# A change to a kernel

A Trainium2 kernel in Tile. Each change is traced through the code before it is run; then its result is given, and at the end why.

## The inputs

From the reference program:

~~~python
kernel_name = 'mk_conv_attn_hybrid_d2_conv_nhwc128_b553b7'
def setup_inputs(seed: int = 0):
    np.random.seed(seed)
    _w = jnp.asarray
    def _rec_inputs():
        import jax
        import jax.numpy as jnp
        _gk = jax.random.key(seed)
        x = 7.22e-05 + 1 * jax.random.normal(jax.random.fold_in(_gk, 1), (16, 64, 64, 128), jnp.float32)
        return x
    x = _rec_inputs()
    def _L0_conv_setup():
        import jax, jax.numpy as jnp
        import numpy as np
        from jax import lax
        B, H, W_DIM, C = (16, 64, 64, 128)
        KH, KW = (3, 3)
        key = jax.random.key(seed)
        k1, k2 = jax.random.split(key)
        x = jax.random.normal(k1, (B, H, W_DIM, C), dtype=jnp.float32)
        W = jax.random.normal(k2, (KH, KW, C, 2 * C), dtype=jnp.float32) * 0.05
        b = jnp.zeros((2 * C,), dtype=jnp.float32)
        return {'x': x, 'W': W, 'b': b}
    _L0_conv_all = _L0_conv_setup()
    _L0_conv_in = {k: v for k, v in _L0_conv_all.items() if k in ('W', 'b', )}
    del _L0_conv_all
    def _L1_attn_setup():
        import jax, jax.numpy as jnp
        import numpy as np
        DIM = 128
        NUM_HEADS = 8
        key = jax.random.key(seed)
        ks = jax.random.split(key, 5)
        B, L, C = (4, 16384, DIM)
        x = jax.random.normal(ks[0], (B, L, C), dtype=jnp.float32)
        w_qkv = jax.random.normal(ks[1], (C, 3 * C), dtype=jnp.float32) * C ** (-0.5)
        b_qkv = jax.random.normal(ks[2], (3 * C,), dtype=jnp.float32) * 0.02
        w_proj = jax.random.normal(ks[3], (C, C), dtype=jnp.float32) * C ** (-0.5)
        b_proj = jax.random.normal(ks[4], (C,), dtype=jnp.float32) * 0.02
        return {'x': x, 'w_qkv': w_qkv, 'b_qkv': b_qkv, 'w_proj': w_proj, 'b_proj': b_proj}
    _L1_attn_all = _L1_attn_setup()
    _L1_attn_in = {k: v for k, v in _L1_attn_all.items() if k in ('w_qkv', 'b_qkv', 'w_proj', 'b_proj', )}
    del _L1_attn_all
    def _L1_ffn_setup():
        import jax, jax.numpy as jnp
        import numpy as np
        B, S, D, E, H, O, K = (512, 2048, 128, 64, 512, 128, 8)
        key = jax.random.key(seed)
        k0, k1, k2, k3 = jax.random.split(key, 4)
        x = jax.random.normal(k0, (B, S, D), dtype=jnp.float32)
        gate_w = jax.random.normal(k1, (E, D), dtype=jnp.float32) * (1.0 / np.sqrt(D))
        gate_b = jnp.zeros((E,), dtype=jnp.float32)
        weight1 = jax.random.uniform(k2, (E, D + 1, H), dtype=jnp.float32, minval=-1.0, maxval=1.0) * (1.0 / np.sqrt(D + 1))
        weight2 = jax.random.uniform(k3, (E, H + 1, O), dtype=jnp.float32, minval=-1.0, maxval=1.0) * (1.0 / np.sqrt(H + 1))
        return {'x': x, 'gate_w': gate_w, 'gate_b': gate_b, 'weight1': weight1, 'weight2': weight2}
    _L1_ffn_all = _L1_ffn_setup()
    _L1_ffn_in = {k: v for k, v in _L1_ffn_all.items() if k in ('gate_w', 'gate_b', 'weight1', 'weight2', )}
    del _L1_ffn_all
    return {
        "x": x,
        "L0_conv_W": _L0_conv_in["W"],
        "L0_conv_b": _L0_conv_in["b"],
        "L1_attn_w_qkv": _L1_attn_in["w_qkv"],
        "L1_attn_b_qkv": _L1_attn_in["b_qkv"],
        "L1_attn_w_proj": _L1_attn_in["w_proj"],
        "L1_attn_b_proj": _L1_attn_in["b_proj"],
        "L1_ffn_gate_w": _L1_ffn_in["gate_w"],
        "L1_ffn_gate_b": _L1_ffn_in["gate_b"],
        "L1_ffn_weight1": _L1_ffn_in["weight1"],
        "L1_ffn_weight2": _L1_ffn_in["weight2"],
    }
~~~

## The kernel

This version passes the check below. Parts that the changes do not touch are left out, as marked.

~~~python
from contextlib import ExitStack
import concourse.bass as bass
import concourse.tile as tile
from concourse import mybir
from concourse.bass import ds
from concourse.masks import make_identity
from concourse._compat import with_exitstack
F32 = mybir.dt.float32
BF16 = mybir.dt.bfloat16
I32 = mybir.dt.int32
AF = mybir.ActivationFunctionType
ALU = mybir.AluOpType
AX = mybir.AxisListType
PSUM = bass.MemoryType.PSUM
DRAM = bass.MemoryType.DRAM
P = 128
B, IMG, C = 16, 64, 128
NPIX = IMG * IMG
NCH = 8
SW = IMG // NCH
CHW = NPIX // NCH
NA = CHW // P
HEADS, HD = 8, 16
E, FF = 64, 512
NH = NA * HEADS
STEPS = 32
SLOTS = NCH * STEPS
WIN = 32
REACH = 12.0
NSEG = (IMG // 2 + int(REACH)) * SW
SEG0 = CHW - NSEG
GN_EPS, LN_EPS = 1e-5, 1e-5
EG = 4
TAIL_AT = [93, 102, 118, 123]
PREP_AT = [134, 136, 138, 150, 152, 154, 157, 159]
HUGE = -3.0e38
def bcast(ap, axis, n):
    shape = list(ap.shape)
    return ap.unsqueeze(axis).to_broadcast(shape[:axis] + [n] + shape[axis:])
def at_image(ap, b):
    return ap[b : b + 1] if isinstance(b, int) else ap[ds(b, 1)]
def window(k):
    return min(max(SW * k - int(REACH), 0), IMG - WIN)
@with_exitstack
def conv_attn_moe_kernel(
    ctx: ExitStack,
    tc: tile.TileContext,
    x: bass.AP,
# ... lines 49 to 59 left out
):
    nc = tc.nc
    dram = ctx.enter_context(tc.tile_pool(name="dram", bufs=1, space=DRAM))
    t2_d = dram.tile([B, NPIX, C], F32, name="t2_d")
    wt_d = dram.tile([B, E, NPIX], F32, name="wt_d")
    oe_d = dram.tile([B, E, C], F32, name="oe_d")
    const = ctx.enter_context(tc.tile_pool(name="const", bufs=1))
    pooled = const.tile([P, E, B], F32, name="pooled")
    ones = const.tile([P, B], F32, name="ones")
# ... lines 69 to 76 left out
class Plan:
    def __init__(self):
        self.slots = {}
    def add(self, slot, fn):
        self.slots.setdefault(slot, []).append(fn)
    def emit(self, slot):
        for fn in self.slots.get(slot, ()):
            fn()
    def emit_all(self):
        for slot in sorted(self.slots):
            self.emit(slot)
    def take(self, other, lo, hi, shift):
        for slot in sorted(other.slots):
            if lo <= slot < hi:
                for fn in other.slots[slot]:
                    self.add(slot + shift, fn)
class Images:
    def __init__(self, ctx, tc, x, conv_w, conv_b, w_qkv, b_qkv, w_proj, b_proj, gate_w, gate_b,
                 dram, t2_d, wt_d, pooled):
        self.tc, self.nc, self.x = tc, tc.nc, x
        self.t2_d, self.wt_d, self.pooled = t2_d, wt_d, pooled
        nc = tc.nc
        self.xn_d = dram.tile([C, IMG, IMG], F32, name="xn_d")
        self.xin_d = dram.tile([B, NCH, P, NA * C], F32, name="xin_d")
        self.pc_d = dram.tile([C, 3, CHW], BF16, name="pc_d")
        self.cc_d = dram.tile([2, C, CHW], F32, name="cc_d")
        self.cp = cp = ctx.enter_context(tc.tile_pool(name="imgc", bufs=1))
        self.hat = ctx.enter_context(tc.tile_pool(name="hat", bufs=1))
        self.prp = ctx.enter_context(tc.tile_pool(name="prp", bufs=7))
        self.sm = ctx.enter_context(tc.tile_pool(name="sm", bufs=2))
        self.ps_r = ctx.enter_context(tc.tile_pool(name="ps_r", bufs=1, space=PSUM))
        self.ps_y = ctx.enter_context(tc.tile_pool(name="ps_y", bufs=4, space=PSUM))
        self.ps_b = ctx.enter_context(tc.tile_pool(name="ps_b", bufs=1, space=PSUM))
        ps_a = ctx.enter_context(tc.tile_pool(name="ps_a", bufs=1, space=PSUM))
        self.acc = ps_a.tile([P, CHW], F32, name="acc")
        def keep(shape, name, dtype=F32):
            return cp.tile(shape, dtype, name=name)
        self.ident = ident = keep([P, P], "ident")
        make_identity(nc, ident)
        self.big = keep([P, NPIX], "big")
        self.wconv = wconv = keep([P, 9, 2, C], "wconv")
        wraw = self.big[:, : 9 * 2 * C].rearrange("p (t o) -> p t o", t=9)
        nc.sync.dma_start(wraw, conv_w.rearrange("kh kw c o -> c (kh kw) o"))
        for s in range(2):
            nc.vector.tensor_copy(wconv[:, :, s, :], wraw[:, :, s::2])
        self.cb = keep([P, 2], "cb")
        nc.sync.dma_start(self.cb, conv_b.rearrange("(c s) -> c s", s=2))
        self.wqkv = keep([P, 3 * C], "wqkv")
        nc.sync.dma_start(self.wqkv, w_qkv)
        self.bqkv = keep([P, 3, C], "bqkv")
        nc.sync.dma_start(self.bqkv, b_qkv.rearrange("(s c) -> s c", s=3).partition_broadcast(P))
        self.wproj = keep([P, C], "wproj")
        nc.sync.dma_start(self.wproj, w_proj)
        self.bproj = keep([P, C], "bproj")
        nc.sync.dma_start(self.bproj, b_proj.partition_broadcast(P))
        graw = keep([E, C], "graw")
        nc.sync.dma_start(graw, gate_w)
        self.gb = keep([E, 1], "gb")
        nc.sync.dma_start(self.gb, gate_b.unsqueeze(1))
        self.gate = keep([P, E], "gate")
        gps = self.bank("gps")[:, :E]
        nc.tensor.transpose(gps, graw, ident[:E, :E])
        nc.vector.tensor_copy(self.gate, gps)
        self.half = keep([P, NA], "half")
        nc.vector.memset(self.half, -0.5)
        self.one = keep([P, 1], "one")
        nc.vector.memset(self.one, 1.0)
        grp = keep([P, 32], "grp")
        nc.vector.tensor_reduce(grp, ident.rearrange("p (g k) -> p g k", k=4), AX.X, ALU.add)
# ... lines 146 to 187 left out
        for k in range(NCH):
            nc.vector.tensor_scalar(
                self.cbi[:, k : k + 1], jcol, float(window(k)), None, ALU.add)
        for q in range(4):
            ps = slice(32 * q, 32 * (q + 1))
# ... lines 193 to 197 left out
        nc.vector.tensor_scalar(self.cbi, self.cbi, -1.0, 1.0, ALU.mult, ALU.add)
        self.parts = [keep([P, 4, CHW], f"parts{i}", BF16) for i in range(2)]
        for t in self.parts:
            nc.vector.memset(t, 1.0)
        self.red = [keep([P, 8, 32], f"red{o}") for o in range(2)]
        for o in range(2):
            nc.vector.memset(self.red[o], 0.0)
            rflat = self.red[o].rearrange("p t m -> p (t m)")
            for u in range(4):
                nc.vector.memset(
                    rflat[32 * u : 32 * (u + 1), 16 * (u // 2) + (u % 2 ^ o) :: 34], 1.0)
        self.xr = [keep([P, 8, IMG], f"xr{t}") for t in range(8)]
        self.pad = pad = keep([P, IMG + 2, IMG + 2], "pad")
        nc.gpsimd.memset(pad[:, 0, :], 0.0)
        nc.gpsimd.memset(pad[:, IMG + 1, :], 0.0)
        nc.gpsimd.memset(pad[:, 1 : IMG + 1, 0], 0.0)
        nc.gpsimd.memset(pad[:, 1 : IMG + 1, IMG + 1], 0.0)
        self.cd = keep([P, 2, CHW], "cd")
        self.pc = keep([P, 3, CHW], "pc", BF16)
        self.far = keep([P, 2 * NCH], "far")
        self.farthest = keep([P, 1], "farthest")
# ... lines 219 to 223 left out
        self.t1 = [keep([P, NA, C], f"t1{i}") for i in range(2)]
        self.tr = [keep([P, CHW], f"tr{i}") for i in range(2)]
        self.xln = keep([P, NA, C], "xln")
        self.mv = keep([P, NA, 2], "mv")
# ... lines 228 to 241 left out
    def bank(self, name):
        return self.ps_b.tile([P, 512], F32, name=name, tag="b")
    def prep(self, b, turns, slot, norm_slot):
        nc, plan, st = self.nc, Plan(), {}
        xt = at_image(self.x, b).rearrange("b r w c -> (b r w) c").rearrange(
            "(t a p) c -> t p a c", a=NA, p=P)
        def load(t):
            nc.sync.dma_start(self.xl[:, t % 2], xt[t])
        def turn(t):
            st["ps"] = self.bank("xps")
            for a in range(NA):
                nc.tensor.transpose(
                    st["ps"][:, P * a : P * (a + 1)], self.xl[:, t % 2, a, :], self.ident)
        def stats(t):
            v = self.big[:, CHW * t : CHW * (t + 1)]
            nc.scalar.copy(v, st["ps"])
            nc.vector.bn_stats(self.gst[:, t, :], v)
        for t, at in enumerate(turns):
            plan.add(at - 3, lambda t=t: load(t))
            plan.add(at + 0.5, lambda t=t: turn(t))
            plan.add(at + 1, lambda t=t: stats(t))
        gmv = self.gmv
        def group1():
            nc.vector.bn_aggr(gmv[:, 0:2], self.gst)
        def group2():
            st["ps"] = self.bank("gps")
            nc.tensor.matmul(st["ps"][:, 0:2], self.avg, gmv[:, 0:2], start=True, stop=True)
        def group3():
            nc.vector.tensor_copy(gmv[:, 2:4], st["ps"][:, 0:2])
            nc.vector.tensor_tensor(gmv[:, 0:1], gmv[:, 0:1], gmv[:, 2:3], ALU.subtract)
            nc.vector.tensor_tensor(gmv[:, 1:2], gmv[:, 0:1], gmv[:, 0:1], ALU.mult)
        def group4():
            st["ps"] = self.bank("gps")
            nc.tensor.matmul(st["ps"][:, 0:1], self.avg, gmv[:, 1:2], start=True, stop=True)
        def group5():
            nc.vector.scalar_tensor_tensor(
                gmv[:, 3:4], st["ps"][:, 0:1], GN_EPS, gmv[:, 3:4], ALU.add, ALU.add
            )
            nc.gpsimd.tensor_tensor(gmv[:, 3:4], gmv[:, 3:4], self.half[:, 0:1], ALU.pow)
        for i, fn in enumerate((group1, group2, group3, group4, group5)):
            plan.add(slot + i + 0.5 * (i % 2), fn)
        def normalize(t):
            nc.vector.tensor_scalar(
                self.pad[:, 1 + 8 * t : 9 + 8 * t, 1 : 1 + IMG],
                self.big[:, CHW * t : CHW * (t + 1)].rearrange("p (i j) -> p i j", j=IMG),
                gmv[:, 2:3], gmv[:, 3:4], ALU.subtract, ALU.mult,
            )
# ... lines 289 to 291 left out
        def along(s):
            if s == 0:
                nc.vector.tensor_tensor(
                    big[:, :, : mid - 1], pin[:, :, : mid - 1], pin[:, :, 1:mid], ALU.subtract)
                nc.scalar.copy(big[:, :, mid - 1 : mid + 1], pin[:, :, mid - 1 : mid + 1])
            else:
                nc.vector.tensor_tensor(
                    big[:, :, mid + 1 :], pin[:, :, mid + 1 :], pin[:, :, mid : IMG - 1],
                    ALU.subtract)
        def down(r):
            st = self.xl[:, r % 2].rearrange("p a c -> p (a c)").rearrange(
                "p (i j) -> p i j", j=IMG)
            lo, hi = 8 * r, 8 * (r + 1)
            if r == 3:
                nc.vector.tensor_tensor(
                    st[:, :7], big[:, lo : hi - 1], big[:, lo + 1 : hi], ALU.subtract)
                nc.scalar.copy(st[:, 7], big[:, hi - 1])
            elif r == 4:
                nc.vector.tensor_tensor(
                    st[:, 1:], big[:, lo + 1 : hi], big[:, lo : hi - 1], ALU.subtract)
                nc.scalar.copy(st[:, 0], big[:, lo])
            else:
                d = 1 if r < 4 else -1
                nc.vector.tensor_tensor(
                    st, big[:, lo:hi], big[:, lo + d : hi + d], ALU.subtract)
            nc.sync.dma_start(self.xn_d[:, lo:hi, :], st)
        for t in range(NCH):
            plan.add(norm_slot + t // 2, lambda t=t: normalize(t))
            plan.add(norm_slot + 6 + 2 * t, lambda t=t: down(t))
        for s in range(2):
            plan.add(norm_slot + 4 + s, lambda s=s: along(s))
        return plan
    def load_rows(self, t):
        src = self.xn_d.rearrange("(m t h) (s i) j -> t s h i m j", t=8, h=2, s=2)
        for q in range(4):
            self.nc.sync.dma_start(
                self.xr[t][32 * q : 32 * (q + 1)], src[t, q // 2, q % 2])
    def conv(self, k, slot):
        nc, plan, st = self.nc, Plan(), {}
        par, col = divmod(k, 4)
        def tap(s, t):
            if t == 0:
                st["ps"] = self.bank("cps")
            kh, kw = divmod(t, 3)
            nc.tensor.matmul(
                st["ps"], self.wconv[:, t, s, :],
                self.pad[:, kh + par : kh + par + 63 : 2, kw + 16 * col : kw + 16 * col + 16],
                start=(t == 0), stop=(t == 8),
            )
        def coords(s):
            ps, hs = st["ps"], slice(256 * s, 256 * (s + 1))
            off = ps.rearrange("p (r w t) -> p t r w", w=SW, t=2)
            cd = self.cd[:, :, hs].rearrange("p t (r w) -> p t r w", w=SW)
            cb = self.cb[:, s : s + 1]
            nc.vector.scalar_tensor_tensor(
                cd[:, 0], off[:, 0], cb, bcast(self.iot[:, 32 * s : 32 * (s + 1)], 2, SW),
                ALU.add, ALU.add,
            )
            nc.vector.scalar_tensor_tensor(
                cd[:, 1], off[:, 1], cb, bcast(self.iot[:, SW * k : SW * (k + 1)], 1, 32),
                ALU.add, ALU.add,
            )
            nc.vector.tensor_reduce(
                self.far[:, 2 * k + s : 2 * k + s + 1], ps, AX.X, ALU.max,
                apply_absolute_value=True,
            )
        def clip():
            nc.vector.tensor_scalar(self.cd, self.cd, 0.0, float(IMG - 1), ALU.max, ALU.min)
            nc.scalar.copy(self.pc[:, 0], self.cd[:, 0])
            nc.sync.dma_start(self.cc_d[k % 2], self.cd[:, 1])
        def part2():
            nc.vector.tensor_tensor(
                self.cd[:, 0], self.cd[:, 0], self.pc[:, 0], ALU.subtract)
            nc.scalar.copy(self.pc[:, 1], self.cd[:, 0])
        def part3():
            nc.vector.tensor_tensor(
                self.pc[:, 2], self.cd[:, 0], self.pc[:, 1], ALU.subtract)
        def spread():
            nc.sync.dma_start(self.pc_d, self.pc)
            src = self.pc_d.rearrange("(m a c) p n -> a p c m n", m=4, a=2)
            for a in range(2):
                for t in range(3):
                    at = 64 * a + 16 * t
                    nc.sync.dma_start(self.parts[k % 2][at : at + 16], src[a, t])
        for s, at in enumerate((range(5), range(12, 17))):
            for t in range(9):
                plan.add(slot + at[t // 2] + 0.5, lambda s=s, t=t: tap(s, t))
            plan.add(slot + at[-1] + 1, lambda s=s: coords(s))
        for i, fn in enumerate((clip, part2, part3, spread)):
            plan.add(slot + 18 + 2 * i, fn)
        return plan
    def reach(self):
        nc = self.nc
        far = self.sm.tile([P, 1], F32, name="most")
        nc.vector.tensor_reduce(far, self.far, AX.X, ALU.max)
        nc.vector.tensor_tensor(self.farthest, self.farthest, far, ALU.max)
    def sample(self, plan, after):
        nc = self.nc
        rows, cols, prods, ys = {}, {}, {}, {}
        behind = {}
        def load_cols(q):
            k, s = divmod(2 * q, STEPS)
            t, m = divmod(s, 4)
            cols[q] = self.hat.tile([P, 2, CHW], F32, name="chat", bufs=5)
            for u in range(4):
                a, h = u // 2, u % 2
                r0 = 32 * m + 16 * a + 2 * t + h
                step = 32 + (h ^ 1) - h
                nc.sync.dma_start(
                    cols[q][32 * u : 32 * (u + 1)],
                    self.cc_d[k % 2][r0 : r0 + step + 1 : step].partition_broadcast(32),
                )
        def ramp_cols(q):
            k = 2 * q // STEPS
            nc.scalar.activation(
                cols[q], cols[q], AF.Relu, bias=self.cbi[:, k : k + 1],
                scale=self.csc[:, k : k + 1])
        def ramp_rows(i):
            k, s = divmod(i, STEPS)
            t, m = divmod(s, 4)
            parts = self.parts[k % 2]
            ps = self.ps_r.tile([P, 2, 512], F32, name="rps", tag="r")
            for a in range(2):
                for sg in range(2):
                    nc.tensor.matmul(
                        ps[64 * sg : 64 * (sg + 1), a, :NSEG],
                        self.sel[64 * a : 64 * (a + 1), t, sg].rearrange("p h i -> p (h i)"),
                        parts[64 * a : 64 * (a + 1), m, SEG0 * sg : SEG0 * sg + NSEG],
                        start=True, stop=True,
                    )
            rows[i] = self.hat.tile([P, 2, NSEG], F32, name="rhat", bufs=6)
            if m == 2:
                nc.vector.tensor_scalar(rows[i], ps[:, :, :NSEG], 0.0, 1.0, ALU.max, ALU.min)
            else:
                ramp = nc.scalar.activation(
                    rows[i], ps[:, :, :NSEG], AF.Relu, bias=self.one, scale=-1.0)
                nc.scalar.activation(
                    rows[i], rows[i], AF.Relu, bias=self.one, scale=-1.0)
                if i == 4:
                    behind[0] = behind[1] = ramp.ins.name
        def product(j):
            prods[j] = self.prp.tile([P, CHW], F32, name="prod")
            prod = nc.vector.scalar_tensor_tensor(
                prods[j], cols[j // 2][:, j % 2, :], 1.0, ys.pop(j), ALU.min, ALU.mult)
            behind[j + 2] = prod.ins.name
            if j % 2 == 1:
                cols.pop(j // 2)
        def upper(j):
            ys[j] = self.ps_y.tile([P, CHW], F32, name="yps", tag="y")
            half(j, 0, 0, NSEG)
        def half(j, s, lo, hi):
            k, sj = divmod(j, STEPS)
            t, m = divmod(sj, 4)
            for u in range(4):
                a, h = u // 2, u % 2
                g, v = 32 * (2 * s + h), 32 * (2 * a + (h ^ m % 2))
                mm = nc.tensor.matmul(
                    ys[j][v : v + 32, lo:hi],
                    self.xr[t][g : g + 32, 2 * m + a, window(k) : window(k) + WIN],
                    rows[j][g : g + 32, a, lo - SEG0 * s : hi - SEG0 * s],
                    start=(s == 0), stop=(hi == CHW),
                )
                if s == 1:
                    self.tc.add_manual_dep(
                        mm.ins, behind[j],
                        mybir.DependencyInfo(
                            mybir.DependencyClass.Sync, mybir.DependencyReason.DATA),
                        reason="one row group at a time in a bank",
                    )
        pairs = SLOTS // 2
        for p in range(pairs + 3):
            for q in (0, 1) if p == 0 else (p + 1,):
                if q < pairs:
                    load_cols(q)
            for e in range(2):
                i, j = 2 * p + e, 2 * p - 6 + e
                if 0 <= j:
                    product(j)
                if i < SLOTS:
                    ramp_rows(i)
                plan.emit(i)
                plan.emit(i + 0.5)
                after(i - 1)
            if 0 <= p - 2 < pairs:
                ramp_cols(p - 2)
            lower = [j for j in (2 * p - 4, 2 * p - 3) if 0 <= j < SLOTS]
            for j in (2 * p - 2, 2 * p - 1):
                if 0 <= j < SLOTS:
                    upper(j)
            for lo, hi in ((SEG0, NSEG), (NSEG, CHW)):
                for j in lower:
                    half(j, 1, lo, hi)
            for j in lower:
                rows.pop(j)
            if p >= 4 and p % 2 == 0:
                j = 2 * p - 8
                t = j % STEPS // 4
                for m in range(4):
                    nc.tensor.matmul(
                        self.acc[32 * m : 32 * (m + 1), :], self.red[m % 2][:, t, :],
                        prods.pop(j + m), start=(t == 0), stop=(t == 7),
                    )
            after(2 * p + 1)
    def layer_norm(self, src, dst, plan, slot):
        nc, mv, rstd = self.nc, self.mv, self.rstd
        def stats(a):
            st = self.sm.tile([P, nc.vector.BN_STATS_DIM], F32, name="ln_st")
            nc.vector.bn_stats(st, src[:, a, :])
            nc.vector.bn_aggr(mv[:, a, :], st)
        def root():
            nc.gpsimd.tensor_scalar(rstd, mv[:, :, 1], LN_EPS, None, ALU.add)
            nc.gpsimd.tensor_tensor(rstd, rstd, self.half, ALU.pow)
        def scale(a):
            nc.gpsimd.tensor_scalar(
                dst[:, a, :], src[:, a, :], mv[:, a, 0:1], rstd[:, a : a + 1],
                ALU.subtract, ALU.mult,
            )
        for a in range(NA):
            plan.add(slot + a // 2, lambda a=a: stats(a))
            plan.add(slot + 2, lambda a=a: scale(a))
        plan.add(slot + 1, root)
    def tokens(self, b, k, slot):
        nc, plan, st = self.nc, Plan(), {}
        def strip(ap):
            v = at_image(ap, b)
            if len(v.shape) == 4:
                v = v.rearrange("b r w c -> b (r w) c")
            return v.rearrange("b (r q h a) c -> (b q) r h (a c)", r=IMG, q=NCH, h=2)[k]
        def copy(ap, t, load):
            for h in range(2):
                at, rows = strip(ap)[:, h], t.rearrange("(r h) a c -> r h (a c)", h=2)[:, h]
                nc.sync.dma_start(*((rows, at) if load else (at, rows)))
        def add(rel, fn):
            plan.add(slot + rel, fn)
        xres, t1 = self.xres[k % 2], self.t1[k % 2]
        add(-6, lambda: copy(self.x, xres, True))
        add(0, lambda: nc.scalar.copy(self.tr[0], self.acc))
        def first():
            st["ps"] = self.bank("mps")
            for a in range(NA):
                nc.tensor.transpose(
                    st["ps"][:, P * a : P * (a + 1)], self.tr[0][:, a::NA], self.ident
                )
# ... lines 535 to 539 left out
        def turn(src, name):
            st["ps"] = self.bank(name)
            for a in range(NA):
                nc.tensor.transpose(st["ps"][:, P * a : P * (a + 1)], src[:, a, :], self.ident)
        xlnT = self.tr[1].rearrange("d (a p) -> d a p", a=NA)
        add(5.5, lambda: turn(self.xln, "lps"))
        add(6, lambda: nc.scalar.copy(self.tr[1], st["ps"]))
        def qkv_mm(a):
            st["ps"] = self.bank("qps")
            nc.tensor.matmul(st["ps"][:, : 3 * C], xlnT[:, a, :], self.wqkv,
                             start=True, stop=True)
        def qkv_add(a):
            nc.vector.tensor_tensor(
                self.qkv[:, :, a, :],
                st["ps"][:, : 3 * C].rearrange("p (s c) -> p s c", s=3), self.bqkv, ALU.add)
# ... lines 555 to 561 left out
        def ends(i):
            if i == 0:
                nc.scalar.mul(qa, qa, C ** -0.5)
            nc.vector.tensor_reduce(self.kmm[:, i, :], ka, AX.X, ALU.min if i else ALU.max)
        def scores():
            nc.gpsimd.tensor_tensor(top, qa, bcast(self.kmm[:, 0, :], 2, HD), ALU.mult)
            nc.gpsimd.tensor_tensor(den, qa, bcast(self.kmm[:, 1, :], 2, HD), ALU.mult)
# ... lines 569 to 573 left out
        def score(i):
            hs, sc = slice(4 * i, 4 * (i + 1)), self.sc[i % 2]
            nc.gpsimd.tensor_tensor(sc, bcast(qa[:, hs], 3, HD), bcast(ka[:, hs], 2, HD), ALU.mult)
            nc.gpsimd.tensor_tensor(sc, sc, bcast(top[:, hs], 3, HD), ALU.subtract)
        def weigh(i):
            hs = slice(4 * i, 4 * (i + 1))
            nc.gpsimd.tensor_tensor(self.ev, self.sc[i % 2], bcast(va[:, hs], 2, HD), ALU.mult)
# ... lines 581 to 603 left out
        def proj():
            st["ps"] = self.bank("pps")
            for a in range(NA):
                nc.tensor.matmul(st["ps"][:, P * a : P * (a + 1)], attT[:, a, :], self.wproj,
                                 start=True, stop=True)
        def second():
            v = t1.rearrange("p a c -> p (a c)")
            nc.vector.tensor_tensor(v, st["ps"], v, ALU.add)
            copy(self.t2_d, t1, False)
# ... lines 613 to 622 left out
        def gate():
            st["ps"] = self.bank("gps")
            nc.tensor.matmul(st["ps"][:E, :], self.gate, self.tr[1], start=True, stop=True)
        add(rel + 12.5, gate)
        add(rel + 13, lambda: nc.scalar.activation(
            self.logits[:, CHW * k : CHW * (k + 1)], st["ps"][:E, :], AF.Identity,
            bias=self.gb))
        return plan
    def tail(self, b, slot, turns):
        nc, plan, st = self.nc, Plan(), {}
        logits, mark = self.logits, self.big[:E]
        def best():
            nc.vector.max(self.top8, logits)
            nc.vector.tensor_scalar(self.ntop, self.top8[:, 0:1], -1.0, None, ALU.mult)
        def expo(k):
            ks = slice(CHW * k, CHW * (k + 1))
            nc.scalar.activation(
                logits[:, ks], logits[:, ks], AF.Exp, bias=self.ntop,
                accum_out=self.ssum[:, k : k + 1],
            )
        def choose(k):
            ks = slice(CHW * k, CHW * (k + 1))
            nc.vector.scalar_tensor_tensor(
                mark[:, ks], mark[:, ks], HUGE, logits[:, ks], ALU.is_le, ALU.mult
            )
        def total():
            nc.vector.tensor_reduce(self.rsum, self.ssum, AX.X, ALU.add)
            nc.vector.reciprocal(self.rsum, self.rsum)
        def scale(k):
            ks = slice(CHW * k, CHW * (k + 1))
            nc.vector.tensor_scalar(mark[:, ks], mark[:, ks], self.rsum, None, ALU.mult)
        plan.add(slot, best)
# ... lines 655 to 662 left out
        def load(i):
            nc.sync.dma_start(
                self.xl.rearrange("p k a c -> p k (a c)"),
                at_image(self.xin_d, b).rearrange("b n p f -> (b n) p f")[
                    2 * i : 2 * i + 2].rearrange("k p f -> p k f"))
        def turn(i):
            st["ps"] = self.bank("wps")
            for g in range(2 * NA):
                at = CHW * (2 * i + g // NA)
                nc.tensor.transpose(
                    st["ps"][:, E * g : E * (g + 1)],
                    mark[:, at + g % NA : at + CHW : NA], self.ident[:E, :E],
                )
        def copy(i):
            st["wt"] = self.sm.tile([P, 2 * NA * E], F32, name="wtT", bufs=1)
            nc.scalar.copy(st["wt"], st["ps"])
        def add(i):
            st["ps"] = self.bank("pacc")
            for g in range(2 * NA):
                nc.tensor.matmul(
                    st["ps"][:, :E], self.xl[:, g // NA, g % NA, :],
                    st["wt"][:, E * g : E * (g + 1)],
                    start=(g == 0), stop=(g == 2 * NA - 1),
                )
        def keep(i):
            if i == 0:
                nc.vector.tensor_copy(self.pool_sum, st["ps"][:, :E])
            else:
                nc.vector.tensor_tensor(self.pool_sum, st["ps"][:, :E], self.pool_sum, ALU.add)
            if i == NCH // 2 - 1:
                nc.vector.tensor_copy(
                    self.pooled[:, :, b : b + 1] if isinstance(b, int)
                    else self.pooled[:, :, ds(b, 1)], self.pool_sum.unsqueeze(2))
        for i in range(NCH // 2):
            for at, fn in ((-2, load), (0.5, turn), (1, copy), (2.5, add), (3, keep)):
                plan.add(turns[i] + at, lambda fn=fn, i=i: fn(i))
        return plan
    def image(self, b, before, following):
        plan = Plan()
        if before:
            for k in (6, 7):
                plan.take(self.tokens(b - 1, k, STEPS * (k + 1) + 6), SLOTS, 2 * SLOTS, -SLOTS)
            plan.take(self.tail(b - 1, 66, TAIL_AT), 0, SLOTS, 0)
        for k in range(NCH):
            plan.take(self.tokens(b, k, STEPS * (k + 1) + 6), 0, SLOTS, 0)
            if k + 1 < NCH:
                plan.take(self.conv(k + 1, STEPS * k), 0, SLOTS, 0)
        plan.add(SLOTS - STEPS - 8, self.reach)
        if following:
            plan.take(self.prep(b + 1, PREP_AT, 167, 209), 0, SLOTS, 0)
            plan.take(self.conv(0, STEPS * (NCH - 1)), 0, SLOTS, 0)
        at = {SLOTS - STEPS + 4 * t + 8: t for t in range(8)}
        def after(i):
            if following and i in at:
                self.load_rows(at[i])
        self.sample(plan, after)
    def run(self):
        tc = self.tc
        with tc.manual_schedule():
            self.prep(0, range(3, 67, 8), 80, 90).emit_all()
            for t in range(8):
                self.load_rows(t)
            self.conv(0, 0).emit_all()
            self.image(0, False, True)
        with tc.For_i(1, B - 1, 1) as b:
            with tc.manual_schedule():
                self.image(b, True, True)
        with tc.manual_schedule():
            self.image(B - 1, True, False)
            last = Plan()
            for k in (6, 7):
                last.take(self.tokens(B - 1, k, STEPS * (k + 1) + 6), SLOTS, 2 * SLOTS, -SLOTS)
            last.take(self.tail(B - 1, 66, TAIL_AT), 0, SLOTS, 0)
            last.emit_all()
        self.general()
    def general(self):
        tc, nc = self.tc, self.nc
        far, cb = self.farthest, self.cb
        worst = self.sm.tile([P, 1], F32, name="worst")
        nc.vector.tensor_reduce(worst, cb, AX.X, ALU.max, apply_absolute_value=True)
        nc.vector.tensor_tensor(worst, worst, far, ALU.add)
        ps = self.bank("fps")[0:1, :P]
        nc.tensor.transpose(ps, worst, self.ident)
        most = self.sm.tile([1, 1], F32, name="most")
        nc.vector.tensor_reduce(most, ps, AX.X, ALU.max)
        nc.vector.tensor_scalar(most, most, REACH, None, ALU.is_gt)
        flag = self.sm.tile([1, 1], I32, name="flag")
        nc.vector.tensor_copy(flag, most)
        over = nc.values_load(flag[0:1, 0:1], min_val=0, max_val=1)
        with tc.If(over > 0):
            red2 = self.ev.rearrange("p a b c -> p (a b c)")
            with tc.For_i(0, B, 1) as b:
                with tc.manual_schedule():
                    self.prep(b, range(3, 67, 8), 80, 90).emit_all()
                    for t in range(8):
                        self.load_rows(t)
# ... lines 759 to 768 left out
    def sample_all(self, k, red2):
        nc, parts = self.nc, self.parts[k % 2]
        for i in range(STEPS):
            t, m = divmod(i, 4)
            hats = []
            ps = self.ps_r.tile([P, 2, 512], F32, name="rps", tag="r")
            for a in range(2):
                nc.tensor.matmul(
                    ps[:, a, :],
                    self.sel[64 * a : 64 * (a + 1), t].rearrange("p s h i -> p (s h i)"),
                    parts[64 * a : 64 * (a + 1), m, :], start=True, stop=True,
                )
            for c in range(2):
                hats.append(self.hat.tile([P, 2, CHW], F32, name="chat", bufs=5))
# ... lines 783 to 791 left out
            for a in range(2):
                for s in range(2):
                    yps = self.ps_y.tile([P, CHW], F32, name="yps", tag="y")
                    for q in range(4):
                        g = 32 * (2 * s + q % 2)
                        nc.tensor.matmul(
                            yps[32 * q : 32 * (q + 1), :],
                            self.xr[t][g : g + 32, 2 * m + a, 32 * (q // 2) : 32 * (q // 2) + 32],
                            hats[0][g : g + 32, a, :], start=True, stop=True,
                        )
                    prod = self.prp.tile([P, CHW], F32, name="prod")
                    nc.vector.tensor_tensor(prod, hats[1][:, a, :], yps, ALU.mult)
                    u = 2 * t + a
                    nc.tensor.matmul(
                        self.acc[32 * m : 32 * (m + 1), :], red2[:, 32 * u : 32 * (u + 1)], prod,
                        start=(u == 0 and s == 0), stop=(u == 15 and s == 1),
                    )
def experts(ctx, tc, weight1, weight2, pooled, ones, oe_d):
    nc = tc.nc
    wp = ctx.enter_context(tc.tile_pool(name="expw", bufs=3))
    hp = ctx.enter_context(tc.tile_pool(name="exph", bufs=2))
    pp = ctx.enter_context(tc.tile_pool(name="expp", bufs=2, space=PSUM))
    nf = FF // P
    for e0 in range(0, E, EG):
        es = slice(e0, e0 + EG)
        w1 = wp.tile([P, EG, FF], F32, name="w1")
        nc.sync.dma_start(w1, weight1[es, 0:C, :].rearrange("e d f -> d e f"))
        b1 = wp.tile([1, EG, FF], F32, name="b1")
        nc.sync.dma_start(b1, weight1[es, C : C + 1, :].rearrange("e d f -> d e f"))
        w2 = wp.tile([P, EG, nf, C], F32, name="w2")
# ... lines 822 to 825 left out
        b2 = wp.tile([1, EG, C], F32, name="b2")
        nc.scalar.dma_start(b2, weight2[es, FF : FF + 1, :].rearrange("e f o -> f e o"))
        hps = pp.tile([P, EG, nf, B], F32, name="hps")
        for e in range(EG):
            for n in range(nf):
                fs = slice(P * n, P * (n + 1))
                nc.tensor.matmul(hps[:, e, n, :], w1[:, e, fs], pooled[:, e0 + e, :],
                                 start=True, stop=False)
                nc.tensor.matmul(hps[:, e, n, :], b1[:, e, fs], ones[0:1, :],
                                 start=False, stop=True)
        h = hp.tile([P, EG, nf, B], F32, name="h")
        nc.scalar.activation(h, hps, AF.Gelu)
        yps = pp.tile([B, EG, C], F32, name="yps")
        for e in range(EG):
            for n in range(nf):
                nc.tensor.matmul(yps[:, e, :], h[:, e, n, :], w2[:, e, n, :],
                                 start=(n == 0), stop=False)
            nc.tensor.matmul(yps[:, e, :], ones[0:1, :], b2[:, e, :], start=False, stop=True)
        y = hp.tile([B, EG, C], F32, name="y")
        nc.vector.tensor_copy(y, yps)
        nc.sync.dma_start(oe_d[:, es, :], y)
def combine(ctx, tc, t2_d, wt_d, oe_d, out):
    nc = tc.nc
    lp = ctx.enter_context(tc.tile_pool(name="cmb", bufs=3))
    pp = ctx.enter_context(tc.tile_pool(name="cmbp", bufs=4, space=PSUM))
    def strips(image):
        return image.rearrange("(r q h a) c -> r h q (a c)", r=IMG, q=NCH, h=2)
    for b in range(B):
        wt = lp.tile([E, NPIX], F32, name="wt")
        nc.scalar.dma_start(wt, wt_d[b])
        oe = lp.tile([E, C], F32, name="oe")
        nc.scalar.dma_start(oe, oe_d[b])
        t2 = lp.tile([P, NCH, NA, C], F32, name="t2c")
        rows = t2.rearrange("(r h) q a c -> r h q (a c)", h=2)
        for h in range(2):
            nc.sync.dma_start(rows[:, h], strips(t2_d[b])[:, h])
        for k in range(NCH):
            ops = pp.tile([P, NA, C], F32, name="cops")
            for a in range(NA):
                nc.tensor.matmul(ops[:, a, :], wt[:, CHW * k + a : CHW * (k + 1) : NA], oe,
                                 start=True, stop=True)
            nc.vector.tensor_tensor(t2[:, k], t2[:, k], ops, ALU.add)
        for h in range(2):
            nc.sync.dma_start(strips(out[b].rearrange("r w c -> (r w) c"))[:, h], rows[:, h])
_INS = ['x', 'L0_conv_W', 'L0_conv_b', 'L1_attn_w_qkv', 'L1_attn_b_qkv', 'L1_attn_w_proj',
        'L1_attn_b_proj', 'L1_ffn_gate_w', 'L1_ffn_gate_b', 'L1_ffn_weight1', 'L1_ffn_weight2']
_OUTS = [((B, IMG, IMG, C), 'float32')]
def kernel(**inputs):
    import numpy as _np
    import concourse.bacc as _bacc
    import concourse.tile as _tile
    from concourse import mybir as _mybir
    from concourse.bass_utils import run_bass_kernel_spmd as _run
    nc = _bacc.Bacc("TRN2", target_bir_lowering=False, num_devices=1)
    arrays, args = {}, []
    for name in _INS:
        a = _np.ascontiguousarray(inputs[name])
        arrays[f"in_{name}_dram"] = a
        args.append(nc.dram_tensor(f"in_{name}_dram", a.shape, _mybir.dt.from_np(a.dtype), kind="ExternalInput").ap())
    for i, (shape, dtype) in enumerate(_OUTS):
        dt = _mybir.dt.from_np(_np.dtype(dtype))
        args.append(nc.dram_tensor(f"out_{i}_dram", shape, dt, kind="ExternalOutput").ap())
# ... lines 888 to 893 left out
~~~

## The check

Each version is built for the chip and then run in the instruction-level simulator with its race detector on. The run must end, and the outputs must be finite and agree with the reference within bounds. A version can fail by a data race, a semaphore race, a deadlock, NaN or inf, wrong values, a read of memory that it has not written, or a refusal by the build. The simulator fills memory that was never written with NaN and refuses most reads of bytes that still belong to an earlier tile. Tile gives a tile its slot at its first write; tiles of one tag take their slots in the order in which the code first writes them, while other ready work may be reordered; a deadlock over slots is found when the kernel is built. The race detector takes semaphore waits and drains, with what follows from them, as order. Queue order serves between TensorE's matmuls and transposes, except in the row-tile case below; on another engine it does not order a compute instruction's write after an earlier compute instruction's read, whatever the distance. It also counts as data races, when nothing orders them, two engines on one PSUM bank and 32-partition quadrant, reads included; two matmuls from different row tiles of one tiling mode into one bank and quadrant; and two Pool instructions in which different Q7 cores both read or both write the same 16 partitions, the cores being counted from each operand's start partition. A wait on an engine's compute instruction covers its earlier compute instructions. Most reads of SBUF or PSUM bytes last written under another tensor's name are refused, padding included.

## Change 1, to the kernel above

~~~diff
--- before.py
+++ after.py
@@ -105,7 +105,8 @@
         self.prp = ctx.enter_context(tc.tile_pool(name="prp", bufs=7))
         self.sm = ctx.enter_context(tc.tile_pool(name="sm", bufs=2))
         self.ps_r = ctx.enter_context(tc.tile_pool(name="ps_r", bufs=1, space=PSUM))
-        self.ps_y = ctx.enter_context(tc.tile_pool(name="ps_y", bufs=4, space=PSUM))
+        self.ps_y = ctx.enter_context(tc.tile_pool(name="ps_y", bufs=3, space=PSUM))
+        self.ps_c = ctx.enter_context(tc.tile_pool(name="ps_c", bufs=1, space=PSUM))
         self.ps_b = ctx.enter_context(tc.tile_pool(name="ps_b", bufs=1, space=PSUM))
         ps_a = ctx.enter_context(tc.tile_pool(name="ps_a", bufs=1, space=PSUM))
         self.acc = ps_a.tile([P, CHW], F32, name="acc")
@@ -331,7 +332,7 @@
         par, col = divmod(k, 4)
         def tap(s, t):
             if t == 0:
-                st["ps"] = self.bank("cps")
+                st["ps"] = self.ps_c.tile([P, CHW], F32, name="cps", tag="c")
             kh, kw = divmod(t, 3)
             nc.tensor.matmul(
                 st["ps"], self.wconv[:, t, s, :],
@@ -373,12 +374,12 @@
                 for t in range(3):
                     at = 64 * a + 16 * t
                     nc.sync.dma_start(self.parts[k % 2][at : at + 16], src[a, t])
-        for s, at in enumerate((range(5), range(12, 17))):
+        for s, at in enumerate((range(9), range(10, 19))):
             for t in range(9):
-                plan.add(slot + at[t // 2] + 0.5, lambda s=s, t=t: tap(s, t))
+                plan.add(slot + at[t] + 0.5, lambda s=s, t=t: tap(s, t))
             plan.add(slot + at[-1] + 1, lambda s=s: coords(s))
         for i, fn in enumerate((clip, part2, part3, spread)):
-            plan.add(slot + 18 + 2 * i, fn)
+            plan.add(slot + 20 + 2 * i, fn)
         return plan
     def reach(self):
         nc = self.nc
@@ -423,75 +424,68 @@
             if m == 2:
                 nc.vector.tensor_scalar(rows[i], ps[:, :, :NSEG], 0.0, 1.0, ALU.max, ALU.min)
             else:
-                ramp = nc.scalar.activation(
+                nc.scalar.activation(
                     rows[i], ps[:, :, :NSEG], AF.Relu, bias=self.one, scale=-1.0)
                 nc.scalar.activation(
                     rows[i], rows[i], AF.Relu, bias=self.one, scale=-1.0)
-                if i == 4:
-                    behind[0] = behind[1] = ramp.ins.name
         def product(j):
             prods[j] = self.prp.tile([P, CHW], F32, name="prod")
-            prod = nc.vector.scalar_tensor_tensor(
+            nc.vector.scalar_tensor_tensor(
                 prods[j], cols[j // 2][:, j % 2, :], 1.0, ys.pop(j), ALU.min, ALU.mult)
-            behind[j + 2] = prod.ins.name
             if j % 2 == 1:
                 cols.pop(j // 2)
-        def upper(j):
-            ys[j] = self.ps_y.tile([P, CHW], F32, name="yps", tag="y")
-            half(j, 0, 0, NSEG)
-        def half(j, s, lo, hi):
+        def half(j, s):
             k, sj = divmod(j, STEPS)
             t, m = divmod(sj, 4)
-            for u in range(4):
-                a, h = u // 2, u % 2
-                g, v = 32 * (2 * s + h), 32 * (2 * a + (h ^ m % 2))
-                mm = nc.tensor.matmul(
-                    ys[j][v : v + 32, lo:hi],
-                    self.xr[t][g : g + 32, 2 * m + a, window(k) : window(k) + WIN],
-                    rows[j][g : g + 32, a, lo - SEG0 * s : hi - SEG0 * s],
-                    start=(s == 0), stop=(hi == CHW),
-                )
-                if s == 1:
-                    self.tc.add_manual_dep(
-                        mm.ins, behind[j],
-                        mybir.DependencyInfo(
-                            mybir.DependencyClass.Sync, mybir.DependencyReason.DATA),
-                        reason="one row group at a time in a bank",
+            if s == 0:
+                ys[j] = self.ps_y.tile([P, CHW], F32, name="yps", tag="y")
+            for lo, hi in ((0, NSEG),) if s == 0 else ((SEG0, NSEG), (NSEG, CHW)):
+                for u in range(4):
+                    a, h = u // 2, u % 2
+                    g, v = 32 * (2 * s + h), 32 * (2 * a + (h ^ m % 2))
+                    mm = nc.tensor.matmul(
+                        ys[j][v : v + 32, lo:hi],
+                        self.xr[t][g : g + 32, 2 * m + a, window(k) : window(k) + WIN],
+                        rows[j][g : g + 32, a, lo - SEG0 * s : hi - SEG0 * s],
+                        start=(s == 0), stop=(hi == CHW),
                     )
-        pairs = SLOTS // 2
-        for p in range(pairs + 3):
-            for q in (0, 1) if p == 0 else (p + 1,):
-                if q < pairs:
-                    load_cols(q)
-            for e in range(2):
-                i, j = 2 * p + e, 2 * p - 6 + e
-                if 0 <= j:
-                    product(j)
-                if i < SLOTS:
-                    ramp_rows(i)
-                plan.emit(i)
-                plan.emit(i + 0.5)
-                after(i - 1)
-            if 0 <= p - 2 < pairs:
-                ramp_cols(p - 2)
-            lower = [j for j in (2 * p - 4, 2 * p - 3) if 0 <= j < SLOTS]
-            for j in (2 * p - 2, 2 * p - 1):
-                if 0 <= j < SLOTS:
-                    upper(j)
-            for lo, hi in ((SEG0, NSEG), (NSEG, CHW)):
-                for j in lower:
-                    half(j, 1, lo, hi)
-            for j in lower:
-                rows.pop(j)
-            if p >= 4 and p % 2 == 0:
-                j = 2 * p - 8
+                    if s == 0:
+                        behind[j] = mm.ins.name
+                    else:
+                        self.tc.add_manual_dep(
+                            mm.ins, behind[j],
+                            mybir.DependencyInfo(
+                                mybir.DependencyClass.Sync, mybir.DependencyReason.DATA),
+                            reason="one row group at a time in a bank",
+                        )
+        for i in range(SLOTS + 8):
+            if i % 2 == 0:
+                for q in (0, 1) if i == 0 else (i // 2 + 1,):
+                    if 2 * q < SLOTS:
+                        load_cols(q)
+            j = i - 4
+            if 0 <= j < SLOTS:
+                product(j)
+            if i < SLOTS:
+                ramp_rows(i)
+            plan.emit(i)
+            if 0 <= i - 2 < SLOTS:
+                half(i - 2, 0)
+            if 0 <= i - 3 < SLOTS:
+                half(i - 3, 1)
+                rows.pop(i - 3)
+            plan.emit(i + 0.5)
+            if i % 2 == 1 and 0 <= i - 3 < SLOTS:
+                ramp_cols((i - 3) // 2)
+            if i % 4 == 0 and i >= 8:
+                j = i - 8
                 t = j % STEPS // 4
                 for m in range(4):
                     nc.tensor.matmul(
                         self.acc[32 * m : 32 * (m + 1), :], self.red[m % 2][:, t, :],
                         prods.pop(j + m), start=(t == 0), stop=(t == 7),
                     )
-            after(2 * p + 1)
+            after(i)
     def layer_norm(self, src, dst, plan, slot):
         nc, mv, rstd = self.nc, self.mv, self.rstd
         def stats(a):
@@ -709,7 +703,7 @@
                 plan.take(self.conv(k + 1, STEPS * k), 0, SLOTS, 0)
         plan.add(SLOTS - STEPS - 8, self.reach)
         if following:
-            plan.take(self.prep(b + 1, PREP_AT, 167, 209), 0, SLOTS, 0)
+            plan.take(self.prep(b + 1, PREP_AT, 167, 211), 0, SLOTS, 0)
             plan.take(self.conv(0, STEPS * (NCH - 1)), 0, SLOTS, 0)
         at = {SLOTS - STEPS + 4 * t + 8: t for t in range(8)}
         def after(i):
~~~

### Trace

1. Hunks in order.
- Pools: `ps_y` goes from 4 to 3 bufs; new PSUM pool `ps_c`, 1 buf.
- `tap`: the conv accumulator moves from tag "b" to tag "c", shape [P, 512] fp32.
- Conv plan: one tap per slot; `clip`..`spread` start at `slot + 20`.
- `ramp_rows`, `product`: old `behind` entries removed.
- `half`: allocates `ys[j]` at s=0; s=1 matmuls take a Sync dependency on the last s=0 matmul.
- Main loop: one step per `i`, range 264; new order of `product`, `half`, `ramp_cols`, reduce, `after`.
- `image`: `norm_slot` 209 becomes 211.

2. PSUM space. `rps` [P,2,512] fp32 is 2 banks, `ps_y` 3, `ps_c` 1, `ps_b` 1, `acc` 1: 8 banks, the limit. `cps` is 2 KiB, one matmul output of 32×16 = 512 columns, a legal destination.

3. `ys` slots, 3 bufs. `half(j,0)` is at i=j+2, `half(j,1)` at j+3, `product(j)` at j+4. At i=6: `product(2)` releases ys[2], then `half(4,0)` writes ys[4] while ys[3] is live. At most 2 are live in program order. Last trip: ys[255] is written at 257 and 258 and read at 259. No slot cycle.

4. `cols`, 5 bufs. Loads: q=0,1 at i=0, q at i=2q-2 afterwards. `ramp_cols(q)` is at i=2q+3; products of j=2q, 2q+1 are at 2q+4, 2q+5, so the ramp precedes both. Loading q=5 at i=8 needs q=0 released, which happened at i=5. At i=8, q=1 was released at 7, so live tiles are 2,3,4,5. Last ramp: i=257, q=127. `rows` (6 bufs) lives from i to i+3, 4 live. `prods` (7 bufs): at i=8 `product(4)` precedes the reduce of 0..3, so 5 are live. Last reduce: i=260, j=252, t=7.

5. Row tiles in one `ys` bank. For s=0, g is 0 or 32; for s=1, g is 64 or 96; v for a given u is the same for both s. Within one s the four u write four different quadrants, and both column ranges of s=1 use the same g for the same v. The conflict is s=0 against s=1 on a quadrant. The Trainium skill, PSUM — Partial Sum Buffer, says software must separate row tiles in a bank. Every s=1 matmul has `add_manual_dep(mm.ins, behind[j], Sync)` on the u=3 matmul of s=0, set one step earlier. The check counts a wait on an engine's compute instruction as covering its earlier compute ones, so u=0..2 are covered. Is the slot's next user separated? `half(j+3,0)` waits for the release by `product(j)`, which read after the s=1 matmuls. Whether the builder emits a wait for a TensorE-to-TensorE Sync edge is not printed; the edge's class asks for one.

6. Accumulation bits. NSEG=352, SEG0=160. s=0 with `start=True` clears the quadrant's bits and writes 0:352; s=1 adds on 160:352 and overwrites 352:512, where bits are clear. All 512 columns are written before `product`.

7. Removed waits. The old edges to `product` and `ramp` served only as the row-tile separation, now carried by step 5. Data dependencies on `rows`, `xr`, `ys` remain tile accesses.

8. `acc`. Chunk k's last reduce is j=32k+28 at i=32k+36; the next chunk's first is j=32k+32 at i=32k+40. `tokens` copies `acc` at slot `32(k+1)+6` = 32k+38, between the two. For k=7 the reduce at 260 ends the image, and the copy falls at slot 6 of the next image, before i=8.

9. Conv for chunk k+1, base 32k. s=0 taps at 0.5..8.5, `coords(0)` at 9; s=1 taps at 10.5..18.5, `coords(1)` at 19. `clip` 20, `part2` 22, `part3` 24, `spread` 26. `parts[(k+1)%2]` is first read by `ramp_rows` at +32 and was last read in chunk k-1. `cc_d[(k+1)%2]` is written at +20 and first read by `load_cols(16(k+1))` at i=32k+30; chunk k-1's last load was at 32k-4. Both orders hold. `reach` at 216 follows `coords(1)` of conv 7 at 211 and precedes conv 0 of the next image at 233.

10. Does `normalize` overwrite `pad` while conv 7 still reads it? The last tap of conv 7 is at 192+18.5 = 210.5; `normalize(0)` is at 211. The move from 209 closes this. `normalize` runs 211..214, `along` 215 and 216, and the next conv 0 starts at 224.5 with `pad` complete. In `run`, `emit_all` sorts slots, so the prologue conv keeps its order.

11. `down(t)` writes `xn_d[:, 8t:8t+8]` at slot 211+6+2t: 217..231. `load_rows(t)` is at 232+4t. From `(m t h)`, index t selects channels and reads all image rows, so `load_rows(0)` needs every `down`. `down(7)` at 231 precedes `after(232)`. `down` stages in `xl`, whose other users in `prep` end by 159.5 and in `tail` by 125.5.

12. Does `load_rows(t)` overwrite `xr[t]` before chunk 7 finishes reading it? The last reader is j=224+4t+3, whose `half(j,1)` is at i=230+4t, before 232+4t. For t=7: read at 258, load at 260, inside range 264. The next image first reads `xr[7]` at i=30. Each t loads once, since `after(i)` is called once per i.

13. Tag "b". Conv leaves it, which removes users. Integer slot i is still emitted before i+0.5, so the order among the `tokens`, `tail` and `prep` entries that use tag "b" is unchanged. Deciding slots in `tokens` are left out. `big` is read by `normalize`, rewritten by `along` and read by `down` in the same relative order, shifted by 2; the `tail` of the next image uses it from slot 68.

14. `general`. `sample_all` allocates one `yps`, reads it into `prod`, then allocates the next, so 3 bufs suffice. Lines 759 to 768 and 783 to 791 are left out. `cps` allocation inside the `If` mirrors the former `bank` call, with its one slot freed by `coords`.

15. Queue cycles. All allocations in steps 3, 4 and 9 follow, in program order, the release they need, so in-order queues under `manual_schedule` can progress. The new edge points backward in program order on TensorE.

16. Weighing. No fault certain on every schedule was found in indices, slots or values. The riskiest new access is the s=1 matmul into `ys[j]` from row tiles 64 and 96, closed by `add_manual_dep(mm.ins, behind[j], ...Sync...)`. Should that edge yield queue order only, a PSUM row-tile race would come first. The forecast is a pass, with a data race as the next most likely result.

Verdict before the run: it passes the check (chance of passing: 66 in 100).

### Result

The version failed with a data race.

~~~text
PsumBankConflict: PSUM bank conflict (core 0): PE WRITE(yps_465) and the earlier PE WRITE(yps_465) both use PSUM bank 2, partitions 0-31, and nothing orders them: the earlier instruction is PE instruction #80 and engine PE is only synchronized with PE instructions through #79. PSUM collision: two Tensor Engine matmuls from different row tiles (stationary operands at SBUF partitions 0 and 64, tiling mode 32x32) write the same PSUM bank quadrant (partitions 0-31 and 0-31) without ordering. The PE array runs different row tiles of one tiling mode concurrently; on trn2 this is NRT error 1004 (PSUM_COLLISION) at 4 or more fp32 columns per matmul and silently wrong sums at 1-2 columns.
Prior Instruction I-466 :  PE Matmult wait:S[DMAHW2_49]>=80 out=[dt.float32@yps_465_set:[[512, 32], [1, 352]]] in=[dt.float32@rhat_439_set:[[704, 32], [1, 352]], dt.float32@xr0_204_set:[[512, 32], [1, 32]]] start_tensor_calc=True stop_tensor_calc=False tile_size=(32, 32) tile_position=(0, 0) 
Current Instruction I-484 :  PE Matmult out=[dt.float32@yps_465_set+160:[[512, 32], [1, 192]]] in=[dt.float32@rhat_439_set+45056:[[704, 32], [1, 192]], dt.float32@xr0_204_set+32768:[[512, 32], [1, 32]]] start_tensor_calc=False stop_tensor_calc=False tile_size=(32, 32) tile_position=(64, 0) 
~~~

## Trying a fix

Step 5 took the Sync edge for a wait, and step 16 named this race as the risk. I-466 is PE #80, the u=0 matmul of `half(0, 0)`, row tile 0, columns 0:352. I-484 is the u=0 matmul of `half(0, 1)`, row tile 64, columns from 160. I-484 prints no wait, and PE is synchronized only through #79. The edge from `behind[j] = mm.ins.name` starts and ends on PE, so it gave queue order, which does not separate row tiles. A repair needs a wait through another engine. `half(j - 1, 1)` follows `half(j, 0)` on PE at i=j+2, and `product(j - 1)` on Vector reads its result at i=j+3, before `half(j, 1)`. No product precedes j=0; the Scalar ramp of `ramp_rows(3)` reads matmuls issued after `half(0, 0)`. Restoring these edges keeps the one-step loop.

~~~diff
--- before.py
+++ after.py
@@ -425,12 +425,15 @@
                 nc.vector.tensor_scalar(rows[i], ps[:, :, :NSEG], 0.0, 1.0, ALU.max, ALU.min)
             else:
-                nc.scalar.activation(
+                ramp = nc.scalar.activation(
                     rows[i], ps[:, :, :NSEG], AF.Relu, bias=self.one, scale=-1.0)
                 nc.scalar.activation(
                     rows[i], rows[i], AF.Relu, bias=self.one, scale=-1.0)
+                if i == 3:
+                    behind[0] = ramp.ins.name
         def product(j):
             prods[j] = self.prp.tile([P, CHW], F32, name="prod")
-            nc.vector.scalar_tensor_tensor(
+            prod = nc.vector.scalar_tensor_tensor(
                 prods[j], cols[j // 2][:, j % 2, :], 1.0, ys.pop(j), ALU.min, ALU.mult)
+            behind[j + 1] = prod.ins.name
             if j % 2 == 1:
                 cols.pop(j // 2)
@@ -450,7 +453,5 @@
                         start=(s == 0), stop=(hi == CHW),
                     )
-                    if s == 0:
-                        behind[j] = mm.ins.name
-                    else:
+                    if s == 1:
                         self.tc.add_manual_dep(
                             mm.ins, behind[j],
~~~

Every `half(j, 1)` now waits for a Vector or Scalar instruction that itself waited for a PE matmul after all of `half(j, 0)`, so the row tiles are ordered. Each edge points backward in program order and adds no tile, so slots and the eight PSUM banks stay as counted. For j=0, i=3 has m=3 and takes the Scalar branch. The remaining risk is a later fault, perhaps in left-out lines, hidden behind this early message. Chance of passing: 85 in 100.

The patched version passed the check.

The pass confirms the cure: order through `product` or `ramp` satisfies the check between the row tiles, and no second fault shows. The edits were tested together, none alone, and the patched version was not run on a chip. It keeps the one-step loop, 3 `ys` slots and the separate conv bank. It gives up the freedom of `half(j, 1)` to start before `product(j - 1)` is done. A wait through another engine was said to be needed, which is too strict: the check also takes a drain as order. No drain was tried here.

## Why change 1 failed

The check accepts queue order between TensorE matmuls except across row tiles of one tiling mode that write one bank and quadrant. The Trainium skill, PSUM — Partial Sum Buffer, leaves that separation to software. Before the change, the s=1 matmuls waited for `product(j - 2)`, or for the `ramp` at `i == 4` when j is 0 or 1. Twelve matmuls stand between the first pair in program order; whether they keep it apart on a chip is unsettled (not run).

The trace in hindsight. Step 5 reached the right pair and closed it on an assumption: "Whether the builder emits a wait for a TensorE-to-TensorE Sync edge is not printed; the edge's class asks for one." Its "so u=0..2 are covered" is false, since the edge made no wait that could cover them. No cross-engine chain was sought as a second protection. Tracing one would have shown that the matmuls of `ramp_rows(3)` wait only for the reader of the previous `rps`, whose matmuls precede `half(0,0)`.

Step 7 is false: "now carried by step 5". It dismissed the removed lines without asking why they named a VectorE `product` and a ScalarE `ramp` under the reason "one row group at a time in a bank". With them gone, no such chain reached `half(0,0)` before `half(0,1)`.

Step 16 named this exact race as the alternative, yet ranked it below a pass. Its "closed by" repeats the false conclusion of step 5. The counts of steps 3, 4 and 6 hold on recount.

To carry over. When matmuls from different row tiles write one PSUM bank and quadrant, and a change points their manual dependency at another TensorE instruction, do not count that edge as a wait. Look for a drain between the two writes, or trace a chain through another engine's instruction that itself waited for a matmul at or after the earlier write.
